# A change to a kernel

A Trainium2 kernel in Tile for eight cores. Each change is traced through the code before it is run; then its result is given, and at the end why.

## The inputs

From the reference program:

~~~python
kernel_name = 'mk_adaln_ffn_d1_seqx_r8_1d7a0b'
~~~

The reference program's inputs, by name, type and shape, before any split over the cores:

~~~text
x: bfloat16 [8, 128, 256]
cond_2048: bfloat16 [8, 256]
L0_cond_Wq: bfloat16 [128, 128]
L0_cond_Wo: bfloat16 [128, 128]
L0_ffn_gate_w: bfloat16 [32, 256]
L0_ffn_w1: bfloat16 [32, 256, 176]
L0_ffn_w2: bfloat16 [32, 176, 256]
L0_ffn_w3: bfloat16 [32, 256, 176]
L0_ffn_sw1: bfloat16 [256, 352]
L0_ffn_sw2: bfloat16 [352, 256]
L0_ffn_sw3: bfloat16 [256, 352]
~~~

## The kernel

This version passes the check below.

~~~python
from contextlib import ExitStack
import ml_dtypes
import numpy as np
from concourse import bass, mybir
from concourse.libnrt import (
    PhysicalAddress,
    get_dma_mask_from_physical,
    logical_to_physical_core_id,
)
BF = mybir.dt.bfloat16
F32 = mybir.dt.float32
ACT = mybir.ActivationFunctionType
ALU = mybir.AluOpType
AX = mybir.AxisListType
POOL = mybir.EngineType.Pool
NEG = -1e30
SAFE = 240.0
def input_shard_spec():
    m = ("core_a", "core_b", "hbm")
    return {
        "x": (m, None, None),
        "cond_2048": (m, None),
        "L0_ffn_w1": ("hbm", None, None),
        "L0_ffn_w3": ("hbm", None, None),
        "L0_ffn_w2": (("core_b", "hbm"), None, None),
    }
def _phys(lg, node):
    return logical_to_physical_core_id(lg, node & 1, trn_type="TRN2")
def _sync(tc, a, b):
    tc.add_manual_dep(
        a.ins,
        b.ins.name,
        mybir.DependencyInfo(mybir.DependencyClass.Sync, mybir.DependencyReason.DATA),
        reason="order of loads",
    )
def kernel(tc, ins, outs):
    nc = tc.nc
    out = outs[0]
    x, cond = ins["x"], ins["cond_2048"]
    Wq, Wo = ins["L0_cond_Wq"], ins["L0_cond_Wo"]
    gw = ins["L0_ffn_gate_w"]
    w1, w2, w3 = ins["L0_ffn_w1"], ins["L0_ffn_w2"], ins["L0_ffn_w3"]
    sw1, sw2, sw3 = ins["L0_ffn_sw1"], ins["L0_ffn_sw2"], ins["L0_ffn_sw3"]
    lt = np.repeat(np.tril(np.ones((8, 8)), -1), 128, axis=1).astype(ml_dtypes.bfloat16)
    lt_d = nc.inline_tensor(lt, name="lt_d")
    with ExitStack() as st:
        cp = st.enter_context(tc.sbuf_pool(name="cp", bufs=1))
        wp = st.enter_context(tc.sbuf_pool(name="wp", bufs=1))
        wk = st.enter_context(tc.sbuf_pool(name="wk", bufs=3))
        pp = st.enter_context(tc.psum_pool(name="pp", bufs=1))
        def ring(shape, dt, name):
            return pp.tile(shape, dt, tag="r", name=name, bufs=6)
        x_sb = cp.tile([128, 256], BF, name="x_sb")
        wq_sb = cp.tile([128, 128], BF, name="wq_sb")
        wo_sb = cp.tile([128, 128], BF, name="wo_sb")
        mcol = cp.tile([128, 2], BF, name="mcol")
        mrow = cp.tile([1, 256], BF, name="mrow")
        gw_sb = cp.tile([32, 256], BF, name="gw_sb")
        lt_sb = cp.tile([1, 8, 128], BF, name="lt_sb")
        warm = cp.tile([1, 2], F32, name="warm")
        nc.sync.dma_start(out=wq_sb[:], in_=Wq[:, :])
        nc.sync.dma_start(out=x_sb[:], in_=x[0])
        nc.sync.dma_start(out=wo_sb[:], in_=Wo[:, :])
        ident = cp.tile([128, 128], BF, name="ident")
        tri = cp.tile([128, 128], BF, name="tri")
        ones = cp.tile([128, 128], BF, name="ones")
        wqT = cp.tile([128, 8, 32], BF, name="wqT")
        th = cp.tile([128, 32], F32, name="th")
        wqc = cp.tile([128, 128], BF, name="wqc")
        v_sb = cp.tile([128, 2, 8, 17], BF, name="v_sb")
        s1 = wp.tile([128, 2, 352], BF, name="s1")
        s3 = wp.tile([128, 2, 352], BF, name="s3")
        s2 = wp.tile([128, 3, 256], BF, name="s2")
        W1 = [wp.tile([128, 2, 8, 176], BF, name=f"w1_{b}") for b in range(4)]
        W3 = [wp.tile([128, 2, 8, 176], BF, name=f"w3_{b}") for b in range(4)]
        W2 = [wp.tile([128, 11, 256], BF, name=f"w2_{b}") for b in range(4)]
        S2 = wp.tile([128, 11, 256], BF, name="S2")
        ST = [wp.tile([128, 2, 2, 2, 2, 176], BF, name=f"st{b}") for b in range(4)]
        every = cp.tile([1, 8, 32], BF, name="every")
        yall = [cp.tile([128, 4, 256], BF, name=f"yall{g}") for g in range(2)]
        for g in range(2):
            nc.vector.memset(yall[g][:], 0.0)
        nc.gpsimd.memset(ones[:], 1.0)
        nc.gpsimd.dma_start(out=mcol[:], in_=cond[0].rearrange("(p j) -> p j", j=2))
        nc.gpsimd.affine_select(
            out=ident[:], in_=ones[:], pattern=[[-1, 128]], compare_op=ALU.is_equal,
            fill=0.0, base=0, channel_multiplier=1,
        )
        nc.gpsimd.dma_start(out=mrow[:], in_=cond[:, :])
        nc.gpsimd.dma_start(out=gw_sb[:], in_=gw[:, :])
        cc = st.enter_context(
            tc.collective(
                replica_groups=[list(range(8))],
                shared_outs=[every[:], yall[0][:], yall[1][:]] + [t[:] for t in W1 + W3 + W2],
                sems=16,
            )
        )
        landed = {}
        def load(key, out_, in_):
            d = nc.sync.dma_start(out=out_, in_=in_)
            done = list(landed.values())
            if len(done) >= 4:
                _sync(tc, d, done[-4])
            landed[key] = d
        def stage(b):
            for k, w in enumerate((w1, w3)):
                for q in range(2):
                    e0 = 8 * q + 2 * b
                    load(
                        (b, k, q),
                        ST[b][:, k, q],
                        w[e0 : e0 + 2].rearrange("e (p j) i -> p e (j i)", j=2),
                    )
        w2v = w2.rearrange("e i d -> (e i) d").rearrange("(p m) d -> p m d", m=11)
        stage(0)
        load("s1", s1[:], sw1[:, :].rearrange("(p j) i -> p j i", j=2))
        load("s3", s3[:], sw3[:, :].rearrange("(p j) i -> p j i", j=2))
        load("d0", S2[0:64], w2v[0:64])
        stage(1)
        stage(2)
        load("s2a", s2[:, 0:2], sw2[0:256].rearrange("(m p) d -> p m d", p=128))
        load("s2b", s2[0:96, 2], sw2[256:352])
        load("d1", S2[64:128], w2v[64:128])
        stage(3)
        cs, ls, ys = cc.sems[0], cc.sems[1], cc.sems[2:4]
        ws, vs = (cc.sems[4:8], cc.sems[8:12]), cc.sems[12:16]
        def to(arm, q):
            r = arm.logical % 8
            p = PhysicalAddress.from_phys(_phys(arm.logical - r + q, arm.node_id_4))
            return dict(rid=p.rid, pnc=p.pnc)
        def share(seq):
            for arm in tc.SwitchCoreId([POOL], n=256):
                r = arm.logical % 8
                z, q4 = r & 1, r & 3
                for kind, b in seq:
                    if kind == "d":
                        pieces = [
                            (
                                [bass.Src(S2[32 * b : 32 * b + 32])],
                                [
                                    bass.Dst(
                                        W2[b][32 * q4 : 32 * q4 + 32],
                                        write_sem=vs[b].sem,
                                        **to(arm, c),
                                    )
                                    for c in (r, r ^ 1, r ^ 2, r ^ 3)
                                ],
                            )
                        ]
                    else:
                        pieces = [
                            (
                                [bass.Src(ST[b][:, kind, q, e, j])],
                                [
                                    bass.Dst(
                                        (W1, W3)[kind][b][:, j, 4 * z + 2 * q + e],
                                        write_sem=ws[kind][b].sem,
                                        **to(arm, c),
                                    )
                                    for c in (r, r ^ 1)
                                ],
                            )
                            for q in range(2)
                            for e in range(2)
                            for j in range(2)
                        ]
                    cc.remote_dma_fused(
                        [bass.RemoteDMATransfer(pieces=pieces, dma_engine_mask=0xFFFF)],
                        local_sem=ls,
                    )
            for kind, b in seq:
                if kind == "d":
                    cc.wait_inc(vs[b], 64, acquire=[W2[b][:]])
                else:
                    cc.wait_inc(ws[kind][b], 32, acquire=[(W1, W3)[kind][b][:]])
        share([(0, 0)])
        share([(1, 0)])
        pid = nc.gpsimd.partition_id()
        nc.gpsimd.dma_start(
            out=lt_sb[:], in_=lt_d[bass.ds(pid, 1), :].rearrange("o (r p) -> o r p", p=128)
        )
        nc.gpsimd.affine_select(
            out=tri[:], in_=ones[:], pattern=[[1, 128]], compare_op=ALU.is_gt,
            fill=0.0, base=0, channel_multiplier=-1,
        )
        share([("d", 0), ("d", 1)])
        share([(0, 1)])
        share([(1, 1)])
        st.enter_context(
            tc.manual_schedule(
                engines={mybir.EngineType.PE, mybir.EngineType.Activation, mybir.EngineType.DVE}
            )
        )
        nc.vector.memset(warm[:], 0.0)
        nc.scalar.activation(warm[:], warm[:], ACT.Exp)
        nc.vector.memset(wqT[:], 0.0)
        def idle(n):
            for _ in range(n):
                nc.tensor.matmul(dm[:], lhsT=ones[:], rhs=ones[:], start=True, stop=True)
        qT = [cp.tile([128, 2, 128], BF, name=f"qT{u}") for u in range(2)]
        ctxT = cp.tile([128, 2, 128], BF, name="ctxT")
        cT = cp.tile([128, 2, 128], BF, name="cT")
        PA = cp.tile([128, 4, 2, 2, 128], BF, name="PA")
        PB = cp.tile([128, 4, 2, 128], BF, name="PB")
        PC = cp.tile([128, 4, 2, 128], BF, name="PC")
        woT = cp.tile([128, 128], BF, name="woT")
        gwT = cp.tile([128, 2, 32], BF, name="gwT")
        rec = cp.tile([128, 2, 8], F32, name="rec")
        ctxn = cp.tile([128, 2, 8, 16], BF, name="ctxn")
        nmrow = cp.tile([1, 256], BF, name="nmrow")
        xs = cp.tile([128, 1], F32, name="xs")
        xsb = cp.tile([128, 1], BF, name="xsb")
        sq = cp.tile([128, 16, 16], F32, name="sq")
        sqh = cp.tile([128, 16], F32, name="sqh")
        sqm = cp.tile([128, 1], BF, name="sqm")
        big = cp.tile([1, 1], F32, name="big")
        flag = cp.tile([1, 1], mybir.dt.int32, name="flag")
        vmc = cp.tile([128, 1], BF, name="vmc")
        vw = cp.tile([1, 128], BF, name="vw")
        def small(shape, dt, name, tag="m"):
            return pp.tile(shape, dt, tag=tag, name=name)
        dm = small([128, 128], F32, "dm", "c")
        idle(17)
        tp = ring([128, 128], BF, "tp")
        nc.tensor.transpose(tp[:], wq_sb[:], ident[:])
        nc.vector.tensor_copy(wqT[:, :, 0:16], tp[:].rearrange("p (h c) -> p h c", c=16))
        nc.scalar.copy(wqc[:], tp[:])
        idle(4)
        for u in range(2):
            t = ring([128, 256], F32, "qp")
            nc.tensor.matmul(
                t[:],
                lhsT=wqT[:, 4 * u : 4 * u + 4, :].rearrange("p h c -> p (h c)"),
                rhs=x_sb[:].rearrange("d (p j) -> d j p", j=2),
                start=True,
                stop=True,
            )
            eng = nc.scalar.copy if u == 0 else nc.vector.tensor_copy
            eng(qT[u][:].rearrange("p j q -> p (j q)"), t[:])
        vp = ring([128, 2, 8, 16], F32, "vp")
        for t in range(2):
            nc.tensor.matmul(vp[:, t], lhsT=x_sb[:, t::2], rhs=wqc[:], start=True, stop=True)
        nc.scalar.activation(sq[:], vp[:].rearrange("p t h c -> p (t h) c"), ACT.Square)
        wop = small([128, 128], BF, "wop")
        nc.tensor.transpose(wop[:], wo_sb[:], ident[:])
        nc.scalar.copy(woT[:], wop[:])
        sA = [ring([128, 2, 256], F32, "sA") for _ in range(4)]
        for u in range(2):
            for i in range(4):
                nc.tensor.matmul(
                    sA[i][:, u],
                    lhsT=qT[u][32 * i : 32 * i + 32, 0],
                    rhs=qT[u][32 * i : 32 * i + 32].rearrange("p j q -> p (j q)"),
                    start=True,
                    stop=True,
                )
        idle(5)
        for i in range(4):
            nc.scalar.activation(
                PA[:, i].rearrange("p u j q -> p u (j q)"), sA[i][:], ACT.Exp, scale=0.25
            )
        nc.vector.tensor_reduce(sqh[:], sq[:], AX.X, ALU.add)
        nc.vector.tensor_reduce(sqm[:], sqh[:], AX.X, ALU.max)
        sqp = small([1, 128], F32, "sqp")
        nc.tensor.matmul(sqp[:], lhsT=sqm[:], rhs=ident[:], start=True, stop=True)
        for t in range(2):
            nc.vector.tensor_scalar(
                v_sb[:, t, :, 0:16], vp[:, t], mcol[:, t : t + 1], None, ALU.mult
            )
        nc.vector.tensor_reduce(big[:], sqp[:], AX.X, ALU.max)
        for t in range(2):
            nc.vector.tensor_scalar(
                v_sb[:, t, :, 16:17],
                mcol[:, t : t + 1].unsqueeze(1).broadcast_to([128, 8, 1]),
                1e-37,
                None,
                ALU.max,
            )
        nc.vector.tensor_scalar(flag[:], big[:], SAFE, None, ALU.is_gt)
        nc.vector.tensor_reduce(xs[:], x_sb[:], AX.X, ALU.add)
        nc.vector.tensor_scalar(nmrow[:], mrow[:], -1.0, 1.0, ALU.mult, ALU.add)
        nc.vector.tensor_scalar_mul(xsb[:], xs[:], 1.0 / 256.0)
        sB = [ring([128, 2, 128], F32, "sB") for _ in range(4)]
        def scores_b(ii):
            for u in range(2):
                for i in ii:
                    nc.tensor.matmul(
                        sB[i][:, u],
                        lhsT=qT[u][32 * i : 32 * i + 32, 1],
                        rhs=qT[u][32 * i : 32 * i + 32, 1],
                        start=True,
                        stop=True,
                    )
        def flip(pc, ii):
            for k, i in enumerate(ii):
                for u in range(2):
                    nc.tensor.transpose(pc[:, k, u], PA[:, i, u, 1], ident[:])
        def unload(pc, ii):
            n = len(ii)
            nc.vector.tensor_copy(PC[:, ii[0] : ii[0] + n], pc[:, 0:n])
        scores_b([0, 1])
        idle(4)
        pc0 = small([128, 2, 2, 128], BF, "pc0")
        flip(pc0, [0, 1])
        unload(pc0, [0, 1])
        vmp = ring([128, 1], F32, "vmp")
        pc2 = ring([128, 1, 2, 128], BF, "pc2")
        flip(pc2, [2])
        nc.tensor.matmul(vmp[:], lhsT=wqc[:], rhs=xsb[:], start=True, stop=True)
        nc.vector.tensor_copy(vmc[:], vmp[:])
        scores_b([2, 3])
        for i in range(4):
            nc.scalar.activation(PB[:, i], sB[i][:], ACT.Exp, scale=0.25)
        idle(5)
        pc3 = ring([128, 1, 2, 128], BF, "pc3")
        flip(pc3, [3])
        vwp = ring([1, 128], F32, "vwp")
        nc.tensor.matmul(vwp[:], lhsT=vmc[:], rhs=woT[:], start=True, stop=True)
        idle(5)
        unsafe = nc.values_load(
            flag[:],
            engines=(
                mybir.EngineType.PE,
                mybir.EngineType.Activation,
                mybir.EngineType.DVE,
            ),
            skip_runtime_bounds_check_because="the flag is only compared with zero",
        )
        unload(pc2, [2])
        unload(pc3, [3])
        with tc.If(unsafe):
            negm = cp.tile([1, 2, 128], BF, name="negm")
            fb = cp.tile([128, 2, 128], F32, name="fb")
            fl = cp.tile([128, 2, 128], F32, name="fl")
            fm = cp.tile([128, 1], F32, name="fm")
            fp = cp.tile([128, 2, 128], BF, name="fp")
            nc.vector.tensor_scalar(
                negm[:], mrow[:].rearrange("o (p j) -> o j p", j=2), -4 * NEG, 4 * NEG,
                ALU.mult, ALU.add,
            )
            fbp = small([128, 2, 128], F32, "fbp")
            nc.tensor.matmul(fbp[:], lhsT=ones[0:1, :], rhs=negm[:], start=True, stop=True)
            nc.vector.tensor_copy(fb[:], fbp[:])
            for j in range(2):
                for i in range(4):
                    for u in range(2):
                        fs = small([128, 2, 128], F32, "fs")
                        nc.tensor.matmul(
                            fs[:],
                            lhsT=qT[u][32 * i : 32 * i + 32, j],
                            rhs=qT[u][32 * i : 32 * i + 32],
                            start=True,
                            stop=True,
                        )
                        nc.vector.tensor_add(fl[:], fs[:], fb[:])
                        nc.vector.tensor_reduce(fm[:], fl[:], AX.XY, ALU.max)
                        nc.vector.tensor_scalar_mul(fm[:], fm[:], -0.25)
                        nc.scalar.activation(fp[:], fl[:], ACT.Exp, bias=fm[:], scale=0.25)
                        ft = small([128, 2, 128], BF, "ft")
                        for kt in range(2):
                            nc.tensor.transpose(ft[:, kt], fp[:, kt], ident[:])
                        last = PC if j == 0 else PB
                        nc.vector.tensor_copy(PA[:, i, u, j], ft[:, 0])
                        nc.vector.tensor_copy(last[:, i, u], ft[:, 1])
        nc.vector.tensor_copy(vw[:], vwp[:])
        cps = [ring([128, 8, 32], F32, "cps0"), ring([128, 8, 32], F32, "cps1")]
        def context(j):
            for i in range(4):
                for u in range(2):
                    h = 4 * u + i
                    last = PC if j == 0 else PB
                    for kt, l in enumerate((PA[:, i, u, j], last[:, i, u])):
                        nc.tensor.matmul(
                            cps[j][:, h, 0:17],
                            lhsT=l,
                            rhs=v_sb[:, kt, h],
                            start=kt == 0,
                            stop=kt == 1,
                        )
        def normalize(j):
            nc.vector.reciprocal(rec[:, j], cps[j][:, :, 16])
            nc.vector.scalar_tensor_tensor(
                ctxn[:, j],
                cps[j][:, :, 0:16],
                mcol[:, j : j + 1],
                rec[:, j].unsqueeze(2).broadcast_to([128, 8, 16]),
                ALU.mult,
                ALU.mult,
            )
        def turn(j, copy):
            ctp = ring([128, 128], BF, "ctp")
            nc.tensor.transpose(ctp[:], ctxn[:, j].rearrange("p h c -> p (h c)"), ident[:])
            copy(ctxT[:, j], ctp[:])
        def project(j, copy):
            nc.tensor.matmul(
                cps_[j][:], lhsT=ctxT[:, j], rhs=woT[:], start=False, stop=True
            )
            copy(cT[:, j], cps_[j][:])
        nc.scalar.activation(warm[:], warm[:], ACT.Silu)
        context(0)
        normalize(0)
        context(1)
        gwp = ring([128, 2, 32], BF, "gwp")
        for j in range(2):
            nc.tensor.transpose(gwp[:, j], gw_sb[:, j::2], ident[0:32, 0:32])
        cps_ = [ring([128, 128], F32, f"cp{j}") for j in range(2)]
        for j in range(2):
            nc.tensor.matmul(
                cps_[j][:], lhsT=nmrow[:, j::2], rhs=vw[:], start=True, stop=False
            )
        turn(0, nc.scalar.copy)
        idle(3)
        normalize(1)
        nc.vector.tensor_copy(gwT[:], gwp[:])
        turn(1, nc.scalar.copy)
        project(0, nc.vector.tensor_copy)
        idle(2)
        project(1, nc.scalar.copy)
        groups = [(-1, [0, 1, 2])]
        for b in range(4):
            groups += [(b, [0, 1, 2, 3]), (b, [4, 5, 6, 7]), (b, [8, 9, 10])]
        H = {}
        def lhs_of(gi, w, m, j):
            b = groups[gi][0]
            if b < 0:
                nn = 96 if m == 2 else 128
                return (s1, s3)[w][:, j, 128 * m : 128 * m + nn], nn
            return (W1, W3)[w][b][:, j].rearrange("p e i -> p (e i)")[:, m::11], 128
        def up(gi, js, w):
            b, ms = groups[gi]
            if (gi, w) not in H:
                H[gi, w] = ring([128, 4, 128], F32, "hp")
            hp = H[gi, w]
            for j in js:
                for k, m in enumerate(ms):
                    lhs, nn = lhs_of(gi, w, m, j)
                    nc.tensor.matmul(
                        hp[0:nn, k],
                        lhsT=lhs,
                        rhs=cT[:, j],
                        start=j == 0 and k == 0,
                        stop=j == 1,
                        skip_group_check=True,
                    )
        HH = {}
        def act(gi):
            b, ms = groups[gi]
            n = len(ms)
            h1, h3 = H[gi, 0], H[gi, 1]
            sg = wk.tile([128, 4, 128], BF, tag="sg", name="sg")
            hh = wk.tile([128, 4, 128], BF, tag="hh", name="hh", bufs=13)
            cuts = [(slice(0, 128), slice(0, n))]
            if b < 0:
                cuts = [(slice(0, 128), slice(0, 2)), (slice(0, 96), slice(2, 3))]
            for sl, kk in cuts:
                nc.scalar.activation(sg[sl, kk], h1[sl, kk], ACT.Silu)
                nc.vector.tensor_mul(hh[sl, kk], sg[sl, kk], h3[sl, kk])
            HH[gi] = hh
        def gated(gi):
            b, ms = groups[gi]
            n = len(ms)
            h1, h3 = H[gi, 0], H[gi, 1]
            sg = wk.tile([128, 4, 128], BF, tag="sg", name="sg")
            hh = wk.tile([128, 4, 128], BF, tag="hh", name="hh", bufs=13)
            nc.scalar.activation(sg[:, :n], h1[:, :n], ACT.Silu)
            nc.vector.tensor_mul(
                hh[:, :n], h3[:, :n], G[:, b].unsqueeze(1).broadcast_to([128, n, 128])
            )
            nc.vector.tensor_mul(hh[:, :n], hh[:, :n], sg[:, :n])
            HH[gi] = hh
        top = cp.tile([128, 8], F32, name="top")
        rep = cp.tile([128, 32], F32, name="rep")
        ex = cp.tile([128, 32], F32, name="ex")
        es_ = cp.tile([128, 1], F32, name="es_")
        mask = cp.tile([128, 32], BF, name="mask")
        cnt = cp.tile([1, 32], BF, name="cnt")
        gate = cp.tile([128, 32], BF, name="gate")
        keep = cp.tile([128, 32], F32, name="keep")
        G = cp.tile([128, 4, 128], BF, name="G")
        gexp = cp.tile([128, 4, 8, 16], BF, name="gexp")
        mine = cp.tile([128, 256], BF, name="mine")
        up(0, [0], 0)
        up(0, [0], 1)
        rl = small([128, 32], F32, "rl")
        for j in range(2):
            nc.tensor.matmul(rl[:], lhsT=cT[:, j], rhs=gwT[:, j], start=j == 0, stop=j == 1)
        up(0, [1], 0)
        up(0, [1], 1)
        up(1, [0], 0)
        nc.vector.max(out=top[:], in_=rl[:])
        nc.vector.tensor_scalar(th[:], rl[:], top[:, 0:1], 0.5, ALU.subtract, ALU.mult)
        nc.scalar.activation(th[:], th[:], ACT.Tanh)
        nc.vector.memset(top[:, 6:8], 3e38)
        nc.vector.match_replace(
            out=rep[:], in_to_replace=top[:], in_values=rl[:], imm_value=-3e38
        )
        nc.vector.tensor_tensor(mask[:], rep[:], rl[:], ALU.not_equal)
        ct_ps = small([1, 32], F32, "ct_ps")
        up(1, [1], 0)
        up(1, [0], 1)
        nc.tensor.matmul(ct_ps[:], lhsT=ones[:, 0:1], rhs=mask[:], start=True, stop=True)
        nc.vector.tensor_copy(cnt[:], ct_ps[:])
        up(1, [1], 1)
        inc = cc.remote_dma_broadcast_einops(
            every[:], cnt[:], remote_sem=cs, repeat="R p f -> S p R f", local_sem=ls
        )
        cc.wait_inc(cs, inc, acquire=[every[:]])
        share([(0, 2)])
        share([(1, 2)])
        share([("d", 2), ("d", 3)])
        share([(0, 3)])
        share([(1, 3)])
        for w in (0, 1):
            up(2, [0, 1], w)
        act(0)
        for w in (0, 1):
            up(3, [0, 1], w)
        act(1)
        nc.vector.tensor_scalar(rep[:], th[:], -1.0, 1.0, ALU.mult, ALU.add)
        nc.vector.reciprocal(rep[:], rep[:])
        nc.vector.scalar_tensor_tensor(ex[:], th[:], 1.0, rep[:], ALU.add, ALU.mult)
        nc.vector.tensor_reduce(es_[:], ex[:], AX.X, ALU.add)
        nc.vector.reciprocal(es_[:], es_[:])
        for w in (0, 1):
            up(4, [0, 1], w)
        act(2)
        def weigh(gi):
            b, ms = groups[gi]
            n = len(ms)
            hh = HH[gi]
            if b >= 0:
                nc.vector.tensor_mul(
                    hh[:, :n], hh[:, :n], G[:, b].unsqueeze(1).broadcast_to([128, n, 128])
                )
        yps = [None, None]
        def deliver(cols, last):
            for arm in tc.SwitchCoreId([POOL], n=256):
                r = arm.logical % 8
                dst = _phys(arm.logical - r, arm.node_id_4)
                p = PhysicalAddress.from_phys(dst)
                cc.remote_dma(
                    yall[r // 4][:, r % 4, cols],
                    mine[:, cols],
                    remote_sem=ys[r // 4],
                    pid=p.pnc,
                    routing_id=p.rid,
                    dma_engine_mask=get_dma_mask_from_physical(arm.pa.phys, dst),
                )
                if r == 0 and last:
                    for g in range(2):
                        tot = 0
                        for q in range(4 * g, 4 * g + 4):
                            ps = _phys(arm.logical + q, arm.node_id_4)
                            tot += bin(get_dma_mask_from_physical(ps, dst)).count("1")
                        cc.wait_inc(ys[g], 2 * tot, acquire=[yall[g][:]])
        def begin(half, tag):
            yps[half] = small([128, 128], F32, f"yp{half}", tag)
            nc.tensor.matmul(
                yps[half][:],
                lhsT=ident[:],
                rhs=x_sb[:, 128 * half : 128 * half + 128],
                start=True,
                stop=False,
            )
        def down(gi, half):
            b, ms = groups[gi]
            hh, n = HH[gi], len(ms)
            for k, m in enumerate(ms):
                if b < 0:
                    nn = 96 if m == 2 else 128
                    l, r = hh[0:nn, k], s2[0:nn, m]
                else:
                    l, r = hh[:, k], W2[b][:, m]
                nc.tensor.matmul(
                    yps[half][:],
                    lhsT=l,
                    rhs=r[:, 128 * half : 128 * half + 128],
                    start=False,
                    stop=gi == len(groups) - 1 and k == n - 1,
                )
        ps_ = small([128, 32], F32, "ps_")
        nc.tensor.matmul(ps_[:], lhsT=tri[:], rhs=mask[:], start=True, stop=False)
        act(3)
        for r in range(8):
            nc.tensor.matmul(
                ps_[:], lhsT=lt_sb[:, r], rhs=every[:, r], start=False, stop=r == 7
            )
        for w in (0, 1):
            up(5, [0, 1], w)
        nc.vector.scalar_tensor_tensor(keep[:], ps_[:], 256.0, mask[:], ALU.is_lt, ALU.mult)
        nc.vector.scalar_tensor_tensor(gate[:], ex[:], es_[:], keep[:], ALU.mult, ALU.mult)
        for e in range(2):
            nc.vector.tensor_copy(
                gexp[:, :, e::2],
                gate[:]
                .rearrange("p (q b e) -> p b q e", b=4, e=2)[:, :, :, e : e + 1]
                .broadcast_to([128, 4, 4, 16]),
            )
        act(4)
        up(6, [0, 1], 0)
        gps = small([128, 4, 128], F32, "gps")
        for b in range(4):
            nc.tensor.matmul(
                gps[:, b],
                lhsT=gexp[:, b].rearrange("p e i -> p (e i)"),
                rhs=ident[:],
                start=True,
                stop=True,
            )
        act(5)
        up(6, [0, 1], 1)
        nc.scalar.copy(G[:], gps[:])
        weigh(1)
        begin(0, "c")
        down(0, 0)
        weigh(2)
        act(6)
        up(7, [0, 1], 0)
        up(7, [0, 1], 1)
        begin(1, "m")
        down(0, 1)
        weigh(3)
        weigh(4)
        for half in range(2):
            down(1, half)
        for half in range(2):
            down(2, half)
        gated(7)
        for half in range(2):
            down(3, half)
        weigh(5)
        for half in range(2):
            down(4, half)
        for gi in (8, 9):
            up(gi, [0, 1], 1)
            up(gi, [0, 1], 0)
            if gi == 8:
                weigh(6)
            gated(gi)
            for half in range(2):
                down(gi - 3, half)
        for gi in (10, 11, 12):
            up(gi, [0, 1], 1)
            up(gi, [0, 1], 0)
            gated(gi)
            if gi == 10:
                for half in range(2):
                    down(7, half)
        for half, gis in ((0, (8, 9, 10, 11)), (1, (8, 9)), (0, (12,)), (1, (10, 11, 12))):
            for gi in gis:
                down(gi, half)
        ov = out.rearrange("r p f -> p r f")
        for half in range(2):
            cols = slice(128 * half, 128 * half + 128)
            nc.scalar.copy(mine[:, cols], yps[half][:])
            deliver(cols, half == 1)
        nc.scalar.dma_start(out=ov[:, 0], in_=mine[:])
        nc.sync.dma_start(out=ov[:, 1:4], in_=yall[0][:, 1:4])
        nc.scalar.dma_start(out=ov[:, 4:8], in_=yall[1][:])
        cc.wait_inc(
            ls,
            192 + nc.gpsimd.remote_dma_broadcast_local_sem_inc,
            acquire_for_writing=[S2[:], cnt[:]] + [t[:] for t in ST],
            block_collective=True,
        )
~~~

## The check

Each version is built for the chip and then run in the instruction-level simulator with its race detector on. The run must end, and the outputs must be finite and agree with the reference within bounds. A version can fail by a data race, a semaphore race, a deadlock, NaN or inf, wrong values, a read of memory that it has not written, or a refusal by the build. The simulator fills memory that was never written with NaN and refuses most reads of bytes that still belong to an earlier tile. Tile gives a tile its slot at its first write; tiles of one tag take their slots in the order in which the code first writes them, while other ready work may be reordered; a deadlock over slots is found when the kernel is built.

## Change 1, to the kernel above

~~~diff
--- before.py
+++ after.py
@@ -538,13 +538,18 @@
                 r = arm.logical % 8
                 dst = _phys(arm.logical - r, arm.node_id_4)
                 p = PhysicalAddress.from_phys(dst)
+                mask = get_dma_mask_from_physical(arm.pa.phys, dst)
                 cc.remote_dma(
                     yall[r // 4][:, r % 4, cols],
                     mine[:, cols],
                     remote_sem=ys[r // 4],
                     pid=p.pnc,
                     routing_id=p.rid,
-                    dma_engine_mask=get_dma_mask_from_physical(arm.pa.phys, dst),
+                    dma_engine_mask=mask,
+                    local_sem=ls,
+                )
+                cc.wait_inc(
+                    ls, bin(mask).count("1"), acquire_for_writing=[mine[:, cols]]
                 )
                 if r == 0 and last:
                     for g in range(2):
~~~

### Trace

1. The diff has one hunk, in `deliver`. It binds a local `mask` to the engine mask and reuses it in `remote_dma`. It adds `local_sem=ls` to that send. It adds `cc.wait_inc(ls, bin(mask).count("1"), acquire_for_writing=[mine[:, cols]])` in every arm, run once per half. It touches semaphore `ls` (`cc.sems[1]`) and the buffer `mine`; no shape, pool tag or PSUM bank changes.

2. Does the new name `mask` hide the routing tile `mask`? The assignment is inside `deliver`, so it is local to that function. The `ps_` matmul and the `keep` computation sit in `kernel` and read the outer name. `deliver` never uses the tile. That closes it.

3. Who already increments `ls`? Each `remote_dma_fused` in `share` carries `local_sem=ls` with `dma_engine_mask=0xFFFF`. The calls are (0,0), (1,0), d0, d1, (0,1), (1,1), (0,2), (1,2), d2, d3, (0,3), (1,3): twelve sends. At 16 each that is 192, which is the constant in the final wait. `remote_dma_broadcast_einops` adds `remote_dma_broadcast_local_sem_inc`. So thirteen sends use `ls`, and the only earlier wait on it was the last statement, for the whole sum.

4. How much does a new send add? The receiver's wait is `2 * tot`, where `tot` sums popcounts for two halves, so one send gives one increment per set mask bit. The local count by the same rule is popcount(mask) per half, call it k. All increments are 192 + B + 2k, and all waits are k + k + 192 + B, so the sums agree on a core if each arm's waits count only for that arm.

5. Can the added wait be met by the wrong increments? On the first `deliver` (columns 0:128) the Pool queue reaches a wait for k on `ls`, with k at most 16. Nothing has consumed from `ls` before. The first share alone adds 16, so the wait can pass on its count while the send from `mine` has not read a byte. On the second half the threshold is a further k, at most 32 in all, against 192 + B from older sends. Both waits can be met by increments of other sends.

6. Is there a line that orders the older `ls` increments before the new wait? The waits after each share are on `ws` and `vs`, for example `cc.wait_inc(ws[kind][b], 32, ...)`. They count arrivals at this core from other senders and itself, not this core's own completion of all its destinations. Even if all old increments had landed, they would only make `ls` larger, and k would then be met at once. No line subtracts them or waits for 192 + B first. The Trainium skill's DMA engine page warns of this shape: two DMAs in flight on one semaphore let a later one's engine completions fill the count awaited for another.

7. Does the false pass corrupt data? `mine[:, 0:128]` is written once, by `nc.scalar.copy`, and the second half writes columns 128:256. The later `nc.scalar.dma_start(out=ov[:, 0], in_=mine[:])` only reads. No wrong value follows from the early pass; the fault lies in the semaphore itself.

8. Could the Pool queue hang on the new waits? The sends are issued before their waits and need nothing from later Pool work, so increments arrive. Whether `wait_inc` sums thresholds over the arms of `SwitchCoreId` is not in the printed code; if it did, the last wait could ask too much. This remains an unknown.

9. What of the final wait? It releases `S2`, `cnt` and `ST` after 192 + B more. With the extra 2k increments balanced by the two waits it asks for the complete total, so it alone is unambiguous.

10. Weighing: the values would come out right, and no memory access is newly unordered. The added wait on `ls` can be satisfied by any of the thirteen older sends instead of the send it names, on every schedule, with nothing ordering them. A detector for semaphore races should report this first. A hang from arm bookkeeping ranks second. The forecast is a semaphore race.

Verdict before the run: it fails with a semaphore race (chance of passing: 7 in 100).

### Result

The version failed with a semaphore race.

~~~text
concourse.bass_interp.WorkerRaceCondition: Worker process crashed during simulation: 5 (exit code 1), 6 (exit code 1), 7 (exit code 1), 8 (exit code 1)
Worker 5 raised bass_rust.SemaphoreRace: Pool (I-5873) waits for semaphore $102 collective_1_88 >= 8, which can be met by Pool (I-182) (incremented it to 16) and also by Pool (I-4113) (incremented it to 216): on hardware the wait may pass after either.
(The other workers' errors are in this exception's `raised`, and on stderr.)
~~~

## Trying a fix

Step 5 found it: `$102` is `ls`; the wait for 8 is met by I-182's 16, the first share's, while 216 = 192 + 16 + 8 is likely the half's own send. A repair must supply a count of its own for each half's send.

~~~diff
--- before.py
+++ after.py
@@ -93,5 +93,5 @@
                 replica_groups=[list(range(8))],
                 shared_outs=[every[:], yall[0][:], yall[1][:]] + [t[:] for t in W1 + W3 + W2],
-                sems=16,
+                sems=18,
             )
         )
@@ -125,4 +125,5 @@
         cs, ls, ys = cc.sems[0], cc.sems[1], cc.sems[2:4]
         ws, vs = (cc.sems[4:8], cc.sems[8:12]), cc.sems[12:16]
+        ms = cc.sems[16:18]
         def to(arm, q):
             r = arm.logical % 8
@@ -547,8 +548,10 @@
                     routing_id=p.rid,
                     dma_engine_mask=mask,
-                    local_sem=ls,
+                    local_sem=ms[int(last)],
                 )
                 cc.wait_inc(
-                    ls, bin(mask).count("1"), acquire_for_writing=[mine[:, cols]]
+                    ms[int(last)],
+                    bin(mask).count("1"),
+                    acquire_for_writing=[mine[:, cols]],
                 )
                 if r == 0 and last:
~~~

Each of the two new slots receives one send on each core, so no older send and not the other half can meet its count; `ls` again holds only 192 plus the broadcast. The arms may announce different popcounts, and the join then pads a slot nobody else uses. The risks are a limit on `sems` above 16 and a local increment that differs from the popcount; the inferred 216 speaks against the second. Chance of passing: 83 in 100.

The patched version passed the check.

The run confirms that counts on slots of their own, one per half, clear the message; it does not test the split between halves alone, and the patched version was not run on a chip. The patch cures the fault and costs two more semaphores. "A repair must supply a count of its own" is too strong: one wait on `ls` for the sum of every send would be unambiguous too. That I-182 is the first share's is likely, not printed.

## Why change 1 failed

The message reports a wait that different increments can meet. The tool's rule allows such a wait only when the increments that it did not count are ordered after the wait or after the increments that it counted. Before the change the `deliver` sends carried no `local_sem`, and the one wait on `ls` asked for the whole sum.

An early pass frees writes of `mine` columns, and none follow. On a chip the run would come out right; only the checker objects.

The trace in hindsight. Step 5 decided it; step 6 closed the escape.

Step 5 is too wide in "the Pool queue reaches a wait for k on `ls`": without `block_collective=True` the call only declares a count and holds no engine there, though in the message Pool on worker 5 does wait for 8. Step 4 is false in "`tot` sums popcounts for two halves": `tot` sums them over four senders for one half, and the factor 2 stands for the two halves; its conclusion of one increment per mask bit still holds. Step 8's open doubt is settled by the tool's rule, not by the run: arms are not summed; after the join the largest count holds. The hang it feared did not occur in the patched version, which keeps the waits in the arms and ran to its end.

To carry over. When sends are added to a semaphore that earlier unwaited sends also increment, compare the new wait's target with the count already possible there; give each send that has a wait to itself a semaphore of its own, or wait once for the full total of all the sends, or order every send that a wait does not count after that wait or after the increments that it counts.
